# A change to a kernel

A Trainium2 kernel in raw Bass. Each change is traced through the code before it is run; then its result is given, and at the end why.

## The inputs

From the reference program:

~~~python
kernel_name = 'mk_perceiver_d2_seqx_r4_37ab73'
~~~

The reference program's inputs, by name, type and shape:

~~~text
x: float32 [16, 64, 256]
ctx_1024: float32 [16, 1024, 256]
mask_1x1xSxS2_bk0: bool [1, 1, 64, 1024]
L0_xattn_Wq: float32 [256, 256]
L0_xattn_bq: float32 [256]
L0_xattn_Wk: float32 [256, 256]
L0_xattn_bk: float32 [256]
L0_xattn_Wv: float32 [256, 256]
L0_xattn_bv: float32 [256]
L0_xattn_Wo: float32 [256, 256]
L0_xattn_bo: float32 [256]
L0_attn_Wq: float32 [1024, 256]
L0_attn_Wk: float32 [1024, 256]
L0_attn_Wv: float32 [1024, 256]
L0_attn_Wo: float32 [256, 1024]
L0_attn_q_gamma: float32 [64]
L0_attn_q_beta: float32 [64]
L0_attn_k_gamma: float32 [64]
L0_attn_k_beta: float32 [64]
L0_ffn_weights: float32 [256, 256]
L0_ffn_scale: float32 [256]
L0_ffn_bias: float32 [256]
L1_xattn_Wq: float32 [256, 256]
L1_xattn_bq: float32 [256]
L1_xattn_Wk: float32 [256, 256]
L1_xattn_bk: float32 [256]
L1_xattn_Wv: float32 [256, 256]
L1_xattn_bv: float32 [256]
L1_xattn_Wo: float32 [256, 256]
L1_xattn_bo: float32 [256]
L1_attn_ln1_g: float32 [256]
L1_attn_ln1_b: float32 [256]
L1_attn_ln2_g: float32 [256]
L1_attn_ln2_b: float32 [256]
L1_attn_rms_in_w: float32 [256]
L1_attn_Wq: float32 [256, 256]
L1_attn_Wk: float32 [256, 256]
L1_attn_Wv: float32 [256, 512]
L1_attn_conv_q_w: float32 [256, 4]
L1_attn_conv_k_w: float32 [256, 4]
L1_attn_conv_v_w: float32 [512, 4]
L1_attn_Wa: float32 [256, 4]
L1_attn_dt_bias: float32 [4]
L1_attn_A_log: float32 [4]
L1_attn_Wb: float32 [256, 4]
L1_attn_Wg: float32 [256, 512]
L1_attn_o_norm_w: float32 [128]
L1_attn_Wo: float32 [512, 256]
L1_attn_W2: float32 [256, 256]
L1_attn_b2: float32 [256]
L1_ffn_W1: float32 [8, 256, 1024]
L1_ffn_b1: float32 [8, 1024]
L1_ffn_W2: float32 [8, 1024, 256]
L1_ffn_b2: float32 [8, 256]
L1_ffn_Wr: float32 [256, 8]
L1_ffn_br: float32 [8]
~~~

## The kernel

This version passes the check below. Parts that the changes do not touch are left out, as marked.

~~~python
import concourse.bass as bass
from concourse import mybir
from contextlib import ExitStack, contextmanager
import numpy as np
F32 = mybir.dt.float32
BF16 = mybir.dt.bfloat16
U8 = mybir.dt.uint8
U32 = mybir.dt.uint32
ALU = mybir.AluOpType
ACT = mybir.ActivationFunctionType
AXX = mybir.AxisListType.X
P = 128
B, S, D = 16, 64, 256
SK = 1024
N = B * S
NT = N // P
KC = D // P
H, HD = 16, 16
KW, KM = 160, 128
NBLK, NMORE = SK // 32, (SK // 32 - 1) // (KW // 32)
KP = SK - 32 + KW
(SPAN_CNT, SPAN_ACT_R, SPAN_ENDS, SPAN_LOHI, SPAN_GAP, SPAN_LO32, SPAN_GE, SPAN_MORE, SPAN_T16, SPAN_ONEW, SPAN_STEPS,
 SPAN_LAST, SPAN_FLAGS, SPAN_WNUM, SPAN_WST) = 1, 2, 4, 6, 7, 8, 9, 10, 11, 12, 13, 14, 15, 16, 17
(CONST_ONES, CONST_EPS, CONST_PAD, CONST_INIT, CONST_ANYB, CONST_BVB, CONST_MW) = 1, 2, 3, 6, 7, 9, 10
SEEN_ROWS, SEEN_ANY, SEEN_ALL, SEEN_BIG = 1, 2, 3, 4
NU = 2 * NMORE + 2
T_HI, T_GE, T_U, T_NU, NTAB = NBLK, 2 * NBLK, 2 * NBLK + NMORE, 2 * NBLK + NMORE + NU, 2 * NBLK + NMORE + 2 * NU
HA, DA = 16, 64
QKV = HA * DA
# ... lines 30 to 36 stand in the diff
def _layout():
# ... lines 38 to 50 stand in the diff
    ROWS["_"] = (at, 0)
class Names:
    pass
_layout()
NCOLS, NROWS = COLS["_"][0], ROWS["_"][0]
@contextmanager
def stage_semaphores(nc):
    with ExitStack() as ctx:
        taken = []
        ctx.taken = taken
        yield ctx
    nc.clear_and_free_semaphores(taken)
    nc.all_engine_barrier()
def stage_semaphore(nc, ctx, name):
    ctx.taken.append(nc.alloc_semaphore(name))
# ... lines 66 to 71 left out
def ln_vector(dve, c, s, src, dst, w):
    HT = NT // 2
    for g in range(2):
        half = slice(HT * g, HT * g + HT)
        for t in range(HT * g, HT * g + HT):
            dve.bn_stats(w.st[:, t, :], src[:, t, :]).then_inc(s.stats, 1)
# ... lines 78 to 82 left out
    for g in range(2):
# ... lines 84 to 87 left out
        for t in range(HT * g, HT * g + HT):
            dve.tensor_scalar(dst[:, t, :], src[:, t, :], w.mv[:, t, 0:1], w.rs[:, t:t + 1],
# ... lines 90 to 95 left out
def xt_tensor(pe, c, s, src, banks, ready):
    for g in range(2):
        for k in range(KC):
            for t in range(4 * g, 4 * g + 4):
                if k == 0 and ready is not None:
                    pe.wait_ge(ready, t + 1)
                pe.transpose(banks[2 * g + k][:, (t - 4 * g) * P:(t - 4 * g + 1) * P],
                             src[:, t, k * P:(k + 1) * P], c.ident[:, :]).then_inc(s.tp, 1)
# ... lines 104 to 110 left out
def stage_abc(nc, c):
    with stage_semaphores(nc) as ctx:
        def sb(name, shape, dt=F32):
            return ctx.enter_context(nc.sbuf_tensor("a_" + name, shape, dt))
        def sem(name):
            return stage_semaphore(nc, ctx, "a_" + name)
        def sems(prefix, names):
            return {n: sem(prefix + n) for n in names.split()}
# ... lines 119 to 122 left out
        tab = sb("tab", [P, NTAB])
# ... lines 124 to 129 left out
        seen = sb("seen", [P, NBLK + 1])
        cnt = sb("cnt", [P, NBLK + 1])
# ... lines 132 to 136 left out
        ends = sb("ends", [P, 2, NBLK])
# ... lines 138 to 140 left out
        more = sb("more", [P, 1])
        last = sb("last", [P, 1])
# ... lines 143 to 200 left out
        zero = sb("zero", [P, WX])
        bank = [ctx.enter_context(nc.psum_tensor(f"a_bank{i}", [P, 512], F32)) for i in range(8)]
# ... lines 203 to 205 left out
        s_mask, s_tab, s_ident, s_wq, s_wk, s_wv, s_wo, s_rows, s_bw, s_cm, s_cw = (
            sem(n) for n in "mask tab ident wq wk wv wo rows b_weights causal c_weights".split())
        s_ct = [sem(f"ctx{g}") for g in range(4)]
        A0 = sems("a0_", "stats mv lnv rs xn tp xt")
        z = sems("", "const seen madd counts span actp actq acte qproj qbd0 qbd1 bvproj bvwo bo2 xbo")
        L = sems("l_", "ct ctfree qw mw wfree k kev v vev neg nm nmkept probs tp pt pv eof rfl t1 o l folded")
        Lsc = [sem(f"l_scores{j}") for j in range(4)]
        T = sems("s_", "k kev v vev neg nm probs tp pt pv lsum linv spr r t1 t2 ot oproj xout")
        Tsc = [sem(f"s_scores{j}") for j in range(4)]
        U = sems("b_", "wsum wmean wcent xtp xt qproj kproj vproj qsq ksq qss kss qln kln qrs krs qh kh v qtp ktp qt kt "
                       "scores masked av ot oproj xout")
        C = sems("c_", "sign binary scaled xtp xt proj biased clipped xout")
        NB, NC_, ND = (sems(f"n{s_}_", "stats mv lnv rs xn") for s_ in "bcd")
        W = sems("d_", "zero cleared loads fill out")
# ... lines 220 to 226 left out
        def _(sp):
# ... lines 228 to 230 left out
            sp.dma_start(c.ident[:, :], c.d["ident"]).then_inc(s_ident, 16)
# ... lines 232 to 256 left out
            for t, n in ((c.d_wq, "d_wq"), (c.d_wo, "d_wo")):
                sp.dma_start(t[:, :, :], c.d[n].rearrange("(k p) n -> p k n", p=P)).then_inc(W["loads"], 16)
            sp.wait_ge(z["qproj"], 4)
            sp.dma_start(dwk[:, :, :], c.d["d_wk"].rearrange("(k p) n -> p k n", p=P)).then_inc(W["loads"], 16)
            sp.wait_ge(T["k"], B - 1)
            sp.dma_start(dwv[:, :, :], c.d["d_wv"].rearrange("(k p) n -> p k n", p=P)).then_inc(W["loads"], 16)
            sp.wait_ge(T["oproj"], NT)
            for k in range(KC):
                sp.dma_start(ot[:, k, :, :], c.d["ctxt"][0:B, k * P:(k + 1) * P, 0:S].rearrange("b p n -> p b n")
                             ).then_inc(W["loads"], 16)
            sp.wait_ge(W["loads"], 96)
            sp.wait_ge(W["cleared"], 16)
# ... lines 269 to 275 left out
        def _(pool):
# ... lines 277 to 282 left out
            pool.wait_ge(z["seen"], SEEN_ANY)
            pool.tensor_copy(anyb[:, :], anyk[:, 0:1].to_broadcast([P, P])).then_inc(z["const"], 1)
            pool.wait_ge(s_ident, 64)
            for k in range(KC):
                pool.tensor_copy(bvb[:, k, :], c.col("a_bv", k).to_broadcast([P, P])).then_inc(z["const"], 1)
# ... lines 288 to 291 left out
            pool.tensor_copy(mw[:, :], madd[:, bass.ds(lo, KW)]).then_inc(z["const"], 1)
# ... lines 293 to 295 left out
            with pool.Fori(0, steps_) as i:
                at = start_of(pool, i // B)
                pool.wait_ge(L["wfree"], i + 1)
                pool.nop(nofuse=True)
                pool.tensor_copy(qw[:, :, :], qbd[:, :, bass.ds(i % B, 1), :].rearrange("p k b n -> p k (b n)")
                                 ).then_inc(L["qw"], 1)
                pool.tensor_copy(mwl[:, :], madd[:, bass.ds(at, KW)]).then_inc(L["mw"], 1)
            def spread(b):
# ... lines 304 to 306 left out
                for k in range(KC):
                    pool.tensor_tensor(
                        spr[:, b % 2, k, :, :, :],
                        linv[:, b % 2, :].rearrange("p (j k) -> p k j", k=KC)[:, k, :].unsqueeze(2).unsqueeze(3)
                        .to_broadcast([P, 4, 2, HD]),
                        hm[:, :].unsqueeze(1).unsqueeze(3).to_broadcast([P, 4, 2, HD]), ALU.mult).then_inc(T["spr"], 1)
# ... lines 313 to 315 left out
            pool.wait_ge(s_rows, 16)
            pool.wait_ge(z["bvwo"], 1)
            pool.tensor_tensor(bo2[:, :], bvwo[:, :], c.row("a_bo"), ALU.add).then_inc(z["bo2"], 1)
            pool.wait_ge(z["bo2"], 1)
            pool.wait_ge(A0["xn"], NT)
            for t in range(NT):
                pool.tensor_tensor(c.x[:, t, :], c.x[:, t, :], bo2[:, :], ALU.add).then_inc(z["xbo"], 1)
                if t < NT - 1:
                    spread(t + 2)
            for b in range(NT + 1, B):
                spread(b)
# ... lines 327 to 334 stand in the diff
            for k in range(KC):
                i = act.activation(pr[:, p, j, k, :], s_bank[j][:, k * KW:(k + 1) * KW], ACT.Exp,
                                   bias=nms[:, p, j, k:k + 1], accum_out=rsum[:, p, 2 * j + k:2 * j + k + 1])
            i.then_inc(out_sem, 1)
        def keys_out(act, p, out_sem):
            for k in range(KC):
                i = act.activation(ks[:, p, k, :], k_bank[:, k * KW:(k + 1) * KW], ACT.Identity, bias=c.col("a_bk", k))
            i.then_inc(out_sem, 1)
        def values_out(act, p, out_sem):
            act.activation(vs[:, p, :], v_bank[:, 0:D + S], ACT.Copy).then_inc(out_sem, 1)
        @block.scalar
        def _(act):
            act.dma_start(mask32[:, :], c.d["mask2"]).then_inc(s_mask, 16)
            act.dma_start(tab[:, :], c.d["a_tab"]).then_inc(s_tab, 16)
            act.preload_act_table_set("natural_log_exp_and_others")
            def rstd(N_, var, lv, rs, n):
                act.wait_ge(N_["mv"], n)
                act.activation(lv, var, ACT.Ln, bias=eps[:, 0:1]).then_inc(N_["lnv"], 1)
# ... lines 353 to 365 left out
            with act.Fori(0, count_of(act)) as i:
                act.wait_ge(L["k"], i + 1)
                act.nop(nofuse=True)
                keys_out(act, 0, L["kev"])
                act.wait_ge(L["v"], i + 1)
                act.nop(nofuse=True)
# ... lines 372 to 376 left out
            def x_out(dst, src, tp, done, n):
                act.wait_ge(tp, n)
                act.activation(dst.rearrange("p k n -> p (k n)"), src, ACT.Copy).then_inc(done, 1)
# ... lines 380 to 409 left out
            def roots(g, ready, mid, done, t):
                act.wait_ge(ready, t + 1)
                act.activation(lss[:, g, :], ss[:, g, :], ACT.Ln, scale=1.0 / DA, bias=eps[:, 0:1]).then_inc(mid, 1)
                act.wait_ge(mid, t + 1)
                act.activation(rss[:, g, :], lss[:, g, :], ACT.Exp, scale=-0.5).then_inc(done, 1)
            def turned(dst, banks, ready, done, gname, bname, t):
                act.wait_ge(ready, t + 1)
                for i in range(2):
                    a = act.activation(dst[:, 4 * i:4 * i + 4, :].rearrange("p a n -> p (a n)"), banks[i][:, :],
                                       ACT.Identity, scale=c.col(gname, 0), bias=c.col(bname, 0))
                a.then_inc(done, 1)
            def fill_out(i):
                act.wait_ge(W["fill"], i + 1)
                src = q_banks[i % 2][:, :]
                if i < 4:
                    act.activation(c.dk[:, i // 2, (i % 2) * 512:(i % 2 + 1) * 512], src, ACT.Identity,
                                   bias=c.col("d_bk", i // 2)).then_inc(W["out"], 1)
                    return
                if i == 4:
                    act.wait_ge(W["zero"], 3)
# ... lines 430 to 434 left out
                a.then_inc(W["out"], 1)
# ... lines 436 to 477 left out
        def _(dve):
# ... lines 479 to 492 left out
            dve.tensor_reduce(seen[:, 0:NBLK], mu8.rearrange("p (r n) -> p r n", n=32), AXX, ALU.max).then_inc(z["seen"], 1)
            dve.wait_ge(z["seen"], SEEN_ROWS)
            dve.reduce_max(anyk[:, :], seen[:, 0:NBLK], AXX).then_inc(z["seen"], 1)
            dve.wait_ge(z["seen"], SEEN_ANY)
            dve.tensor_scalar(seen[:, NBLK:NBLK + 1], anyk[:, :], -1.0, 1.0, ALU.mult, ALU.add).then_inc(z["seen"], 1)
            dve.tensor_scalar(bigk[:, :], anyk[:, :], BIG, None, ALU.mult).then_inc(z["seen"], 1)
# ... lines 499 to 501 left out
            dve.tensor_copy(cnt[:, :], v_bank[:, 0:NBLK + 1]).then_inc(z["span"], 1)
            dve.wait_ge(z["span"], SPAN_CNT)
            dve.tensor_scalar(act_r[:, :], cnt[:, 0:NBLK], cnt[:, NBLK:NBLK + 1], 0.5, ALU.add, ALU.is_ge).then_inc(z["span"], 1)
            dve.wait_ge(s_tab, 16)
            dve.wait_ge(z["span"], SPAN_ACT_R)
            dve.scalar_tensor_tensor(ends[:, 0, :], act_r[:, :], -2.0 * NBLK, tab[:, T_HI:T_HI + NBLK], ALU.mult, ALU.add).then_inc(z["span"], 1)
            dve.tensor_tensor(ends[:, 1, :], act_r[:, :], tab[:, 0:NBLK], ALU.mult).then_inc(z["span"], 1)
            dve.wait_ge(z["span"], SPAN_ENDS)
            dve.tensor_reduce(lohi[:, 0:1], ends[:, 0, :], AXX, ALU.min).then_inc(z["span"], 1)
            dve.tensor_reduce(lohi[:, 1:2], ends[:, 1, :], AXX, ALU.max).then_inc(z["span"], 1)
# ... lines 512 to 515 left out
            dve.tensor_scalar(ge[:, :], tab[:, T_GE:T_GE + NMORE], gap[:, 0:1], None, ALU.is_le).then_inc(z["span"], 1)
            dve.wait_ge(z["span"], SPAN_GE)
            dve.reduce_sum(more[:, :], ge[:, :], AXX).then_inc(z["span"], 1)
# ... lines 519 to 522 left out
            dve.scalar_tensor_tensor(steps[:, :], more[:, :], 32.0, t16[:, :], ALU.mult, ALU.add).then_inc(z["span"], 1)
            dve.tensor_scalar(last[:, :], more[:, :], 2.0, 1.0, ALU.mult, ALU.add).then_inc(z["span"], 1)
            dve.wait_ge(z["span"], SPAN_ONEW)
            dve.tensor_scalar(flags[:, :], tab[:, T_U:T_U + NU], more[:, 0:1], onew[:, 0:1], ALU.is_gt, ALU.max).then_inc(z["span"], 1)
            dve.wait_ge(z["span"], SPAN_LAST)
            dve.scalar_tensor_tensor(wnum[:, :], tab[:, T_NU:T_NU + NU], last[:, 0:1], tab[:, T_U:T_U + NU], ALU.add, ALU.min).then_inc(z["span"], 1)
            dve.wait_ge(z["span"], SPAN_WNUM)
            dve.wait_ge(z["span"], SPAN_LO32)
            dve.tensor_scalar(wst[:, :], wnum[:, :], float(KW), lo32[:, 0:1], ALU.mult, ALU.add).then_inc(z["span"], 1)
# ... lines 532 to 539 left out
            dve.wait_ge(z["seen"], SEEN_BIG)
# ... lines 541 to 552 left out
            def turned_out(g, src, done):
                a, n = 4 * g, 4 if g < 2 else 2
                dve.tensor_copy(pt[:, a:a + n, :].rearrange("p a n -> p (a n)"), src[:, 0:n * P]).then_inc(done, 1)
# ... lines 556 to 559 left out
            with dve.Fori(0, count_of(dve)) as i:
# ... lines 561 to 575 left out
                dve.tensor_tensor(eof[:, :], c.eo[:, :], fl.to_broadcast([P, 2]), ALU.mult).then_inc(L["eof"], 1)
# ... lines 577 to 580 left out
                dve.tensor_tensor(rfl[:, :], rsum[:, 0, :], fl.to_broadcast([P, 8]), ALU.mult).then_inc(L["rfl"], 1)
# ... lines 582 to 604 left out
            def finish_(b):
                rl = o_bank[:, 256:384].rearrange("p (k s) -> p k s", k=KC)
                o2 = o_bank[:, 0:256].rearrange("p (k e s) -> p k e s", k=KC, e=2)
                if b:
                    dve.wait_ge(T["pv"], 4 * b)
                    dve.scalar_tensor_tensor(t1[:, :, :], o2[:, :, 0, :], c.eo[:, 0:1], oacc[:, b, :, :], ALU.mult,
                                             ALU.add).then_inc(T["t1"], 1)
                    dve.wait_ge(T["t1"], b)
                    dve.scalar_tensor_tensor(t2[:, :, :], o2[:, :, 1, :], c.eo[:, 1:2], t1[:, :, :], ALU.mult,
                                             ALU.add).then_inc(T["t2"], 1)
                    dve.wait_ge(T["t2"], b)
                dve.wait_ge(T["r"], 2 * b + 2)
                dve.tensor_tensor(ot[:, :, b, :], t2[:, :, :] if b else oacc[:, 0, :, :], rl, ALU.mult).then_inc(T["ot"], 1)
            def turned(b, g):
                dve.wait_ge(T["tp"], 3 * (b - 1) + g + 1)
                turned_out(g, t_bank, T["pt"])
            def add(t, src):
                dve.wait_ge(z["xbo"], t + 1)
                dve.wait_ge(T["oproj"], t + 1)
                dve.tensor_tensor(c.x[:, t, :], c.x[:, t, :], src[:, 0:D], ALU.add).then_inc(T["xout"], 1)
                dve.wait_ge(T["xout"], t + 1)
                stats(NB, t, t + 1)
            def center(i, part):
# ... lines 628 to 634 left out
                dve.tensor_tensor(wp, wp, mp.unsqueeze(2).to_broadcast([P, 8, DA]), ALU.add).then_inc(U["wcent"], 1)
# ... lines 636 to 680 left out
            for t in range(NT + 2):
# ... lines 682 to 700 left out
                if 0 < t <= NT:
                    xs = c.x[:, t - 1, :]
                    dve.wait_ge(U["oproj"], t)
                    dve.tensor_tensor(xs, xs, k_banks[0][:, 0:D], ALU.add).then_inc(U["xout"], 1)
                    dve.wait_ge(U["xout"], t)
                    stats(NC_, t - 1, t)
                if t > 1:
                    u = t - 2
                    dve.wait_ge(C["proj"], u + 1)
                    dve.tensor_tensor(y[:, :], k_banks[1][:, 0:D], c.row("c_scale"), ALU.mult).then_inc(C["scaled"], 1)
                    dve.wait_ge(C["scaled"], u + 1)
                    dve.tensor_tensor(y[:, :], y[:, :], c.row("c_bias"), ALU.add).then_inc(C["biased"], 1)
# ... lines 713 to 722 left out
        def _(pe):
# ... lines 724 to 772 left out
            def turn(p, g, done, dst):
                if g < 2:
                    for jj in range(2):
                        for k in range(KC):
                            m = pe.transpose(dst[:, (2 * jj + k) * P:(2 * jj + k + 1) * P], pr[:, p, 2 * g + jj, k, 0:KM],
                                             c.ident[:, :])
                else:
                    for k in range(KC):
                        for j in range(4):
                            m = pe.matmul(dst[32 * j:32 * j + 32, k * P:(k + 1) * P], pr[:, p, j, k, KM:KW], c.ident[:, :],
                                          start=True, stop=True, tile_position=(0, 32 * j), skip_group_check=True)
                m.then_inc(done, 1)
# ... lines 785 to 1064 left out
def stage_kit(nc, ctx, tag, banks=True):
    def sb(name, shape, dt=F32):
        return ctx.enter_context(nc.sbuf_tensor(f"{tag}_{name}", shape, dt))
    def sem(name):
        return stage_semaphore(nc, ctx, f"{tag}_{name}")
    def sems(names):
        return {n: sem(n) for n in names.split()}
    bank = [ctx.enter_context(nc.psum_tensor(f"{tag}_bank{i}", [P, 512], F32)) for i in range(8)] if banks else None
    return sb, sem, sems, bank
def stage_d(nc, c):
    with stage_semaphores(nc) as ctx:
        sb, sem, sems, _ = stage_kit(nc, ctx, "d", banks=False)
        ps = c.ps
        bank = [ps[:, i * 512:(i + 1) * 512] for i in range(8)]
# ... lines 1079 to 1088 left out
        sh = sb("sh", [P, 2, 512])
# ... lines 1090 to 1137 left out
        def _(act):
# ... lines 1139 to 1154 left out
            def turned(t, r):
                act.wait_ge(z["tp"], 2 * t + r + 1)
                if t:
                    act.wait_ge(z["pv"], t)
                act.activation(pt[:, r, :, :].rearrange("p a n -> p (a n)"), bank[4], ACT.Copy).then_inc(z["pt"], 1)
# ... lines 1160 to 1211 left out
        def _(dve):
# ... lines 1213 to 1227 left out
            for t in range(NT + 3):
# ... lines 1229 to 1236 left out
                    dve.scalar_tensor_tensor(h[:, u % 2, :], h0[:, u % 2, :], rms[:, u % 2:u % 2 + 1], c.row("e_rms"),
                                             ALU.mult, ALU.mult).then_inc(z["h"], 1)
                if 1 < t < NT + 2:
                    u = t - 2
                    xs = c.x[:, u, :]
# ... lines 1242 to 1263 left out
        def _(pe):
# ... lines 1265 to 1293 left out
            def turn(t, r):
                pe.wait_ge(z["normed"], 2 * t + r + 1)
                pe.wait_ge(z["pt"], 2 * t + r)
                for i in range(2):
                    for k in range(KC):
                        at = slice((2 * i + k) * P, (2 * i + k + 1) * P)
                        m = pe.transpose(bank[4][:, at], pr[:, t % 2, r, at], c.ident[:, :])
                m.then_inc(z["tp"], 1)
# ... lines 1302 to 1375 left out
def stage_e(nc, c):
    with stage_semaphores(nc) as ctx:
        sb, sem, sems, _ = stage_kit(nc, ctx, "e", banks=False)
        ps = c.ps
        bank = [ps[:, i * 512:(i + 1) * 512] for i in range(8)]
# ... lines 1381 to 1384 left out
        wqkv, wab, wg, wo, w2 = c.e_wqkv, c.e_wab, c.e_wg, c.e_wo, c.e_w2
# ... lines 1386 to 1394 left out
        u, re, nabs, ex, zz, z2, po, sp, dec, bk, rq2 = (
# ... lines 1396 to 1440 left out
            pool.tensor_tensor(u[:, :, :], u[:, :, :], c.row("e_dt").unsqueeze(1).to_broadcast([P, NT, HG]), ALU.add
                               ).then_inc(z["u"], 1)
# ... lines 1443 to 1501 left out
                pool.tensor_tensor(c.x[:, t, :], c.x[:, t, :], x1[:, t, :], ALU.add).then_inc(z["xs"], 1)
        @block.scalar
        def _(act):
# ... lines 1505 to 1527 left out
            def rows_out(src):
# ... lines 1529 to 1607 left out
            act.activation(osd[:, :], oss[:, :], ACT.Sqrt, scale=1.0 / VD, bias=eps[:, 0:1]).then_inc(z["osd"], 1)
# ... lines 1609 to 1614 left out
            for t in range(NT):
                act.wait_ge(z["b2"], t + 1)
                act.activation(xn[:, t, :], h[:, t, :], ACT.Gelu).then_inc(z["gel"], 1)
        @block.vector
        def _(dve):
# ... lines 1620 to 1622 left out
            def conv(i):
                m = MS[i]
                at = 1024 * (i if i < 4 else 2 + i % 2)
                src = ps[:, at:at + 1024].rearrange("p (b s) -> p b s", s=S)
# ... lines 1627 to 1631 left out
                    a = dve.scalar_tensor_tensor(o_[:, :, back:S], src[:, :, 0:S - back], c.col("e_cw", 4 * m + 3 - back),
                                                 o_[:, :, back:S], ALU.mult, ALU.add)
# ... lines 1634 to 1656 left out
            def turned(g, n):
                dve.wait_ge(z["x"], n)
                dve.transpose(octet(xT, g), octet(x_, g)).then_inc(z["xt"], 1)
            dve.wait_ge(z["lc"], 2)
            dve.tensor_tensor(xT[:, :, :], lc[:, :, :], mt[:, 0:1, :].to_broadcast([P, NB, 32]), ALU.mult).then_inc(z["xt0"], 1)
# ... lines 1662 to 1689 left out
            for i, t in enumerate(VT):
                dve.wait_ge(z["vt"], i + 1)
                dve.tensor_tensor(bv[:, t, :, :], bank[t].rearrange("p (h n) -> p h n", n=VD),
                                  beta[:, t, :].unsqueeze(2).to_broadcast([P, HG, VD]), ALU.mult).then_inc(z["bv"], 1)
# ... lines 1694 to 1704 left out
            for t in range(NT):
                dve.tensor_tensor(de[:, t, :, :], bank[t].rearrange("p (h n) -> p h n", n=VD),
                                  ors[:, 4 * t:4 * t + 4].unsqueeze(2).to_broadcast([P, HG, VD]), ALU.mult).then_inc(z["on"], 1)
# ... lines 1708 to 1719 left out
                dve.tensor_tensor(h[:, t, :], bank[4 + t // 2][:, (t % 2) * D:(t % 2 + 1) * D], c.row("e_w2b"),
                                  ALU.add).then_inc(z["b2"], 1)
            for t in range(NT):
                dve.wait_ge(z["gel"], t + 1)
                dve.wait_ge(z["xs"], t + 1)
                dve.tensor_tensor(c.x[:, t, :], c.x[:, t, :], xn[:, t, :], ALU.add).then_inc(z["xout"], 1)
        @block.tensor
        def _(pe):
# ... lines 1728 to 1767 left out
            def inner(first, at, r, done):
                for t in range(NT):
                    for b2 in range(2):
                        for cc in range(2):
                            tok = slice(t * P + b2 * S, t * P + b2 * S + S)
                            col = at + S * (2 * t + cc)
# ... lines 1774 to 1880 left out
            for t in range(NT):
                pe.wait_ge(l2.xt, 4)
                for kk in range(KC):
                    i = pe.matmul(bank[4 + t // 2][:, (t % 2) * D:(t % 2 + 1) * D], ht[:, kk, t * P:(t + 1) * P], w2[:, kk, :],
# ... lines 1885 to 1887 left out
def stage_f(nc, c, out):
    with stage_semaphores(nc) as ctx:
        sb, sem, sems, bank = stage_kit(nc, ctx, "f")
        FC = F // P
        slots = c.slots
        xb = sb("xb", [P, NT, WX])
        xn = xb[:, :, 0:D]
        xt = sb("xt", [P, KC, N])
        w1 = sb("w1", [P, E, KC, F])
        w2 = sb("w2", [P, E, FC, D])
        wr = sb("wr", [P, KC, E])
        before = sb("before", [P, P])
        ones = sb("ones", [P, P])
        tab = sb("tab", [P, E + E * NT + E * E])
        iota = tab[:, 0:E]
        over = tab[:, E:E + E * NT].rearrange("p (e k) -> p e k", e=E)
        prior = tab[:, E + E * NT:].rearrange("p (e f) -> p e f", e=E)
        lg, sh, ex, eq, cand, hot, posm, posh = (sb(n, [P, NT, E]) for n in "lg sh ex eq cand hot posm posh".split())
        mx, se, ix, pos = (sb(n, [P, NT]) for n in "mx se ix pos".split())
        run = sb("run", [P, NT + 1, E])
        cmp_ = sb("cmp", [P, E, NT])
        more, cnt, first = (sb(n, [P, E]) for n in "more cnt first".split())
# ... lines 1910 to 1925 stand in the diff
            eng.wait_ge(z["ends"], 2)
            at = 0
            for e in range(E):
                end = eng.value_load(ends[0:1, e:e + 1], min_val=e + 1, max_val=MAXT)
                with eng.Fori(at, end) as i:
                    body(e, i)
                at = end
            return at
        @block.sync
        def _(sp):
            sp.dma_start(wr[:, :, :], c.d["f_wr"].rearrange("(k p) n -> p k n", p=P)).then_inc(z["small"], 16)
            sp.dma_start(before[:, :], c.d["before"]).then_inc(z["small"], 16)
            sp.dma_start(ones[:, :], c.d["ones"]).then_inc(z["small"], 16)
            sp.dma_start(tab[:, :], c.d["f_tab"]).then_inc(z["small"], 16)
            sp.dma_start(ids[:, :], c.d["f_ids"]).then_inc(z["ids"], 16)
            for e in range(E):
                if e > 1:
                    sp.wait_ge(s_w[e - 2], 32)
                if e == 3:
                    sp.wait_ge(z["scattered"], 16 * NT)
                sp.dma_start(w1[:, e, :, :], c.d["f_w1"][e, :, :].rearrange("(k p) n -> p k n", p=P)).then_inc(s_w[e], 16)
                sp.dma_start(w2[:, e, :, :], c.d["f_w2"][e, :, :].rearrange("(k p) n -> p k n", p=P)).then_inc(s_w[e], 16)
        @block.gpsimd
        def _(pool):
            for t in range(NT):
                pool.tensor_copy(xb[:, t, D:2 * D], c.x[:, t, :]).then_inc(z["xcopy"], 1)
            pool.wait_ge(z["ids"], 16)
            pool.tensor_copy(xb[:, :, WX - 1:WX].bitcast(U32).rearrange("p t n -> p (t n)"), ids[:, :]).then_inc(z["xcopy"], 1)
            pool.wait_ge(z["xcopy"], NT + 1)
            pool.wait_ge(z["rse"], 1)
            pool.wait_ge(z["posi"], 1)
# ... lines 1957 to 1978 stand in the diff
        @block.scalar
        def _(act):
            ln_scalar(act, s, c.w)
            xt_scalar(act, s, bank, xt)
            act.wait_ge(z["sh"], NT)
# ... lines 1984 to 2002 stand in the diff
            ln_vector(dve, c, s, c.x, xn, c.w)
            dve.wait_ge(z["logits"], 1)
            dve.tensor_tensor(lg[:, :, :], bank[4][:, 0:64].rearrange("p (t n) -> p t n", n=E),
                              c.row("f_br").unsqueeze(1).to_broadcast([P, NT, E]), ALU.add).then_inc(z["lg"], 1)
            dve.wait_ge(z["lg"], 1)
            dve.reduce_max(mx[:, :], lg[:, :, :], AXX).then_inc(z["mx"], 1)
            dve.wait_ge(z["mx"], 1)
            for t in range(NT):
                dve.tensor_scalar(sh[:, t, :], lg[:, t, :], mx[:, t:t + 1], None, ALU.subtract).then_inc(z["sh"], 1)
            dve.wait_ge(z["sh"], NT)
            dve.tensor_scalar(eq[:, :, :], sh[:, :, :], 0.0, -float(E), ALU.is_ge, ALU.mult).then_inc(z["eq"], 1)
            dve.wait_ge(z["eq"], 1)
            dve.wait_ge(z["small"], 64)
            dve.tensor_tensor(cand[:, :, :], eq[:, :, :], iota.unsqueeze(1).to_broadcast([P, NT, E]), ALU.add
                              ).then_inc(z["cand"], 1)
            dve.wait_ge(z["cand"], 1)
            dve.tensor_reduce(ix[:, :], cand[:, :, :], AXX, ALU.min).then_inc(z["ix"], 1)
            dve.wait_ge(z["ix"], 1)
            dve.tensor_tensor(hot[:, :, :], cand[:, :, :], ix[:, :].unsqueeze(2).to_broadcast([P, NT, E]),
                              ALU.is_equal).then_inc(z["hot"], 1)
            dve.memset(run[:, 0, :], 0.0).then_inc(z["run"], 1)
            dve.wait_ge(z["ex"], 1)
            dve.reduce_sum(se[:, :], ex[:, :, :], AXX).then_inc(z["se"], 1)
            dve.wait_ge(z["se"], 1)
            dve.reciprocal(xb[:, :, 2 * D:2 * D + 1].rearrange("p t n -> p (t n)"), se[:, :]).then_inc(z["rse"], 1)
            dve.wait_ge(z["tot"], 1)
            for t in range(NT):
                dve.wait_ge(z["run"], t + 1)
                dve.tensor_tensor(run[:, t + 1, :], run[:, t, :], bank[5][:, E * t:E * t + E], ALU.add).then_inc(z["run"], 1)
            dve.wait_ge(z["run"], NT + 1)
            dve.tensor_tensor(cmp_[:, :, :], run[:, NT, :].unsqueeze(2).to_broadcast([P, E, NT]), over,
                              ALU.is_gt).then_inc(z["cmp"], 1)
            dve.tensor_tensor(posm[:, :, :], run[:, 0:NT, :], bank[4][:, 64:128].rearrange("p (t n) -> p t n", n=E),
                              ALU.add).then_inc(z["posa"], 1)
            dve.wait_ge(z["cmp"], 1)
            dve.reduce_sum(more[:, :], cmp_[:, :, :], AXX).then_inc(z["more"], 1)
            dve.wait_ge(z["more"], 1)
            dve.tensor_scalar(cnt[:, :], more[:, :], 1.0, None, ALU.add).then_inc(z["cnt"], 1)
            dve.wait_ge(z["cnt"], 1)
            dve.tensor_tensor(pri[:, :, :], cnt[:, :].unsqueeze(1).to_broadcast([P, E, E]), prior, ALU.mult).then_inc(z["pri"], 1)
            dve.wait_ge(z["pri"], 1)
            dve.reduce_sum(first[:, :], pri[:, :, :], AXX).then_inc(z["first"], 1)
            dve.wait_ge(z["first"], 1)
            dve.wait_ge(z["posa"], 1)
            dve.scalar_tensor_tensor(posm[:, :, :], first[:, :].unsqueeze(1).to_broadcast([P, NT, E]), float(P),
                                     posm[:, :, :], ALU.mult, ALU.add).then_inc(z["posb"], 1)
            dve.wait_ge(z["posb"], 1)
            dve.tensor_tensor(posh[:, :, :], posm[:, :, :], hot[:, :, :], ALU.mult).then_inc(z["posh"], 1)
            dve.wait_ge(z["posh"], 1)
            dve.reduce_sum(pos[:, :], posh[:, :, :], AXX).then_inc(z["pos"], 1)
            dve.wait_ge(z["pos"], 1)
# ... lines 2054 to 2079 stand in the diff
            pe.wait_ge(z["small"], 64)
            for t in range(NT):
                pe.wait_ge(s.xt, 2 * (t // 4) + 2)
                for kk in range(KC):
                    m = pe.matmul(bank[4][:, E * t:E * t + E], xt[:, kk, t * P:(t + 1) * P], wr[:, kk, :],
                                  start=(kk == 0), stop=(kk == KC - 1))
            m.then_inc(z["logits"], 1)
            pe.wait_ge(z["lg"], 1)
            pe.wait_ge(z["hot"], 1)
            hv = hot[:, :, :].rearrange("p t e -> p (t e)")
# ... lines 2090 to 2129 stand in the diff
        c.xn = sb("xnorm", [P, NT, D])
        c.ident = sb("ident", [P, P])
        c.identb = sb("identb", [P, P], BF16)
        c.eo = sb("evenodd", [P, 2])
        c.cols = sb("cols", [P, NCOLS])
        c.rows = sb("rows", [P, NROWS])
        c.w = Names()
        c.w.st = sb("ln_st", [P, NT, 6])
        c.w.mv = sb("ln_mv", [P, NT, 2])
        c.w.ve = sb("ln_ve", [P, NT])
        c.w.sd = sb("ln_sd", [P, NT])
        c.w.rs = sb("ln_rs", [P, NT])
        c.col = lambda n, i: c.cols[:, COLS[n][0] + i:COLS[n][0] + i + 1]
        c.row = lambda n, i=0, m=None: c.rows[:, ROWS[n][0] + i:ROWS[n][0] + i + (m or ROWS[n][1])]
        with ExitStack() as held_d:
            def sb_d(name, shape, dt=F32):
                return held_d.enter_context(nc.sbuf_tensor(name, shape, dt))
            c.dk = sb_d("d_k", [P, KC, N])
            c.dv = sb_d("d_v", [P, NT, 2, D])
            c.d_wq, c.d_wo = sb_d("d_wq", [P, KC, D]), sb_d("d_wo", [P, KC, D])
            with ExitStack() as held:
                c.b_weights = [held.enter_context(nc.sbuf_tensor(f"b_{n}", [P, k, m], F32)) for n, k, m in (
                    ("wq", KC, QKV), ("wk", KC, QKV), ("wv", KC, QKV), ("wo", QKV // P, D))]
                stage_abc(nc, c)
            c.ps = held_d.enter_context(nc.psum_tensor("de_ps", [P, 4096], F32))
            c.xl = sb_d("e_xl", [P, NT, D])
            c.ht = sb_d("e_ht", [P, KC, N])
# ... lines 2157 to 2164 left out
def kernel(**inputs):
    import numpy as _np
    import concourse.bacc as _bacc
    import ml_dtypes as _ml
    from concourse import mybir as _mybir
    from concourse.bass_utils import run_bass_kernel_spmd as _run
    a = {k: _np.asarray(v) for k, v in inputs.items()}
    col = lambda v: v.reshape(-1, P).T
    mask = _np.ascontiguousarray(a["mask_1x1xSxS2_bk0"][0, 0]).view(_np.uint32)
    cw = _np.concatenate([a["L1_attn_conv_q_w"], a["L1_attn_conv_k_w"], a["L1_attn_conv_v_w"]])
    cols = _np.concatenate(
        [col(a["L0_xattn_bq"]), col(a["L0_xattn_bk"]), col(a["L0_xattn_bv"])]
        + [_np.concatenate([a[n]] * 2).reshape(P, 1) for n in ("L0_attn_q_gamma", "L0_attn_q_beta", "L0_attn_k_gamma",
# ... lines 2178 to 2187 stand in the diff
    even = (part // HD % 2 == 0)
    i2 = _np.tile(_np.eye(S, dtype=_np.float32), (2, 1))
# ... lines 2190 to 2196 stand in the diff
        "ctxt": _np.pad(a["ctx_1024"].transpose(0, 2, 1), ((0, 0), (0, 0), (0, KP - SK))),
        "mask2": _np.concatenate([mask, mask]),
        "cols": cols, "rows": rows,
        "ident": eye, "identb": eye.astype(_ml.bfloat16),
        "a_tab": _np.tile(_np.concatenate([_np.arange(NBLK), _np.arange(NBLK) + 2 * NBLK,
                                           KW // 32 * (1 + _np.arange(NMORE)), _np.arange(NU), -_np.arange(NU)]
                                          ).astype(_np.float32), (P, 1)),
        "half": _np.stack([part < S, part >= S], 1).astype(_np.float32),
        "half32": _np.pad(_np.stack([part < S, part >= S], 1), ((0, 0), (0, 30))).astype(_np.float32),
        "evenodd": _np.stack([even, ~even], 1).astype(_np.float32),
        "a_wq": a["L0_xattn_Wq"], "a_wk": a["L0_xattn_Wk"], "a_wv": a["L0_xattn_Wv"], "a_wo": a["L0_xattn_Wo"],
        "b_wq": a["L0_attn_Wq"].T, "b_wk": a["L0_attn_Wk"].T, "b_wv": a["L0_attn_Wv"].T, "b_wo": a["L0_attn_Wo"].T,
        "causal": _np.tile(_np.triu(_np.ones((S, S))), (2, 1)).astype(_np.float32),
        "c_w": a["L0_ffn_weights"].T,
        "d_wq": a["L1_xattn_Wq"].T, "d_wk": a["L1_xattn_Wk"].T, "d_wv": a["L1_xattn_Wv"].T, "d_wo": a["L1_xattn_Wo"].T,
        "d_masks": _np.concatenate([part[:, None] // HD == _np.arange(P // HD),
                                    part[:, None] // S == _np.arange(2)], axis=1).astype(_np.float32),
        "causalb": _np.tile(_np.triu(_np.full((S, S), -1e30), 1), (2, 1)).astype(_ml.bfloat16),
        "e_wqkv": _np.concatenate([a["L1_attn_Wq"], a["L1_attn_Wk"], a["L1_attn_Wv"]], axis=1),
        "e_wg": a["L1_attn_Wg"], "e_wab": _np.concatenate([a["L1_attn_Wa"], a["L1_attn_Wb"]], axis=1),
        "e_wo": a["L1_attn_Wo"], "e_w2": a["L1_attn_W2"],
        "i2": i2, "i2z": i2 * (_np.arange(S) > 0).astype(_np.float32),
        "levels": _np.tile(_np.stack(levels, 1), (4, 1, 1)).astype(_np.float32),
        "f_w1": a["L1_ffn_W1"], "f_w2": a["L1_ffn_W2"], "f_wr": a["L1_ffn_Wr"],
        "before": _np.triu(_np.ones((P, P)), 1).astype(_np.float32), "ones": _np.ones((P, P), _np.float32),
        "f_ids": _np.arange(N, dtype=_np.uint32).reshape(NT, P).T,
        "f_tab": _np.tile(tab.astype(_np.float32), (P, 1)),
# ... lines 2224 to 2226 left out
    for name, v in arrays.items():
        v = _np.ascontiguousarray(v)
        ins["in_" + name] = v
        d[name] = nc.dram_tensor("in_" + name, v.shape, _mybir.dt.from_np(v.dtype), kind="ExternalInput").ap()
    out = nc.dram_tensor("out_0_dram", (N, D), _mybir.dt.float32, kind="ExternalOutput").ap()
    build(nc, d, out)
    r = _run(nc, [ins], core_ids=[0])
    return _np.asarray(r.results[0]["out_0_dram"]).reshape(B, S, D)
~~~

## The check

Each version is built for the chip and then run in the instruction-level simulator with its race detector on. The run must end, and the outputs must be finite and agree with the reference within bounds. A version can fail by a data race, a semaphore race, a deadlock, NaN or inf, wrong values, a read of memory that it has not written, or a refusal by the build. The simulator fills memory that was never written with NaN and refuses most reads of bytes that still belong to an earlier tile. The race detector takes semaphore waits and drains, with what follows from them, as order. Queue order serves between TensorE's matmuls and transposes, except in the row-tile case below; on another engine it does not order a compute instruction's write after an earlier compute instruction's read, whatever the distance. It also counts as data races, when nothing orders them, two engines on one PSUM bank and 32-partition quadrant, reads included; two matmuls from different row tiles of one tiling mode into one bank and quadrant; and two Pool instructions in which different Q7 cores both read or both write the same 16 partitions, the cores being counted from each operand's start partition. A wait on an engine's compute instruction covers its earlier compute instructions. Most reads of SBUF or PSUM bytes last written under another tensor's name are refused, padding included.

## Change 1, to the kernel above

~~~diff
--- before.py
+++ after.py
@@ -30,7 +30,10 @@
 HG, KD, VD = 4, 64, 128
 E, F = 8, 1024
 BIG = 1.0e9
-MAXT = E - 1 + N // P
+TH = 96
+TS = 2 * TH
+MAXT = E + (N - E) // TS
+SLOTS = (MAXT + 1) * TS
 AB = 128
 WX = 2 * D + 2
 COLS, ROWS = {}, {}
@@ -38,13 +41,13 @@
     at = 0
     for name, n in (("a_bq", 2), ("a_bk", 2), ("a_bv", 2), ("b_qg", 1), ("b_qb", 1), ("b_kg", 1), ("b_kb", 1),
                     ("d_bq", 2), ("d_bk", 2), ("d_bv", 2), ("e_g2", 2), ("e_b2", 2),
-                    ("e_cw", 32), ("f_b1", 64)):
+                    ("e_cw", 32), ("f_b1", 64), ("f_b2", 16)):
         COLS[name] = (at, n)
         at += n
     COLS["_"] = (at, 0)
     at = 0
     for name, n in (("a_bo", 256), ("c_scale", 256), ("c_bias", 256), ("d_bo", 256), ("e_g1", 256), ("e_b1", 256),
-                    ("e_rms", 256), ("e_w2b", 256), ("e_on", 128), ("e_dt", 4), ("e_alog", 4), ("f_b2", 2048),
+                    ("e_rms", 256), ("e_w2b", 256), ("e_on", 128), ("e_dt", 4), ("e_alog", 4),
                     ("f_br", 8)):
         ROWS[name] = (at, n)
         at += n
@@ -327,8 +330,8 @@
             pool.memset(zero[:, 0:WX - 1], 0.0).then_inc(W["zero"], 1)
             pool.memset(zero[:, WX - 1:WX].bitcast(U32), N).then_inc(W["zero"], 1)
             pool.wait_ge(W["zero"], 2)
-            pool.dma_start(c.slots[:, :].rearrange("(p a) d -> p a d", a=MAXT + 1),
-                           zero[:, :].unsqueeze(1).to_broadcast([P, MAXT + 1, WX])).then_inc(W["cleared"], 16)
+            pool.dma_start(c.slots[:, :].rearrange("(p a) d -> p a d", a=SLOTS // P),
+                           zero[:, :].unsqueeze(1).to_broadcast([P, SLOTS // P, WX])).then_inc(W["cleared"], 16)
             pool.wait_ge(T["ot"], B)
             pool.memset(c.dv[:, :, :, :], 0.0).then_inc(W["zero"], 1)
         def exps(act, j, p, out_sem):
@@ -1910,16 +1913,17 @@
         pri = sb("pri", [P, E, E])
         posi = sb("posi", [P, NT], U32)
         ends = sb("ends", [1, E + 1], mybir.dt.int32)
-        xs = sb("xs", [P, WX])
-        xk = sb("xk", [P, 2, D + 2])
-        row = sb("row", [P, 1], U32)
+        xs = sb("xs", [P, 2, D])
+        xk = sb("xk", [P, 2, 2, D + 2])
+        row = sb("row", [P, 2], U32)
         ids = sb("ids", [P, NT], U32)
-        xts = sb("xts", [P, 2, KC, P])
-        hb = sb("hb", [P, FC, P])
-        yb = sb("yb", [P, D])
+        xts = sb("xts", [P, 2, KC, TS])
+        hb = sb("hb", [P, FC, TS])
+        yt = sb("yt", [P, KC, TS])
+        yb = sb("yb", [P, 2, D])
         s = ln_sems(sem, "ln")
-        z = sems("small ids xcopy kept row rows_out logits lg mx sh ex se rse eq cand ix hot rank tot run cmp more cnt pri first posa "
-                 "posb posh pos posi ends scattered xs xst xts hid act ypr yb2 yb stored")
+        z = sems("small ids xcopy row rows_out logits lg mx sh ex se rse eq cand ix hot rank tot run cmp more cnt pri first posa "
+                 "posb posh pos posi ends scattered xs xst xts hid act ypr yt ytp yb stored xk")
         s_w = [sem(f"w{e}") for e in range(E)]
         block = ctx.enter_context(nc.Block())
         def tiles(eng, body):
@@ -1957,22 +1961,18 @@
             for t in range(NT):
                 pool.indirect_dma_start(slots, bass.IndirectOffsetOnAxis(ap=posi[:, t:t + 1], axis=0),
                                         xb[:, t, :], None).then_inc(z["scattered"], 16)
-            pool.wait_ge(z["xs"], 16)
-            pool.tensor_copy(xk[:, 0, :], xs[:, D:WX]).then_inc(z["kept"], 1)
             def write(e, i):
-                pool.wait_ge(z["xs"], i * 16 + 32)
+                pool.wait_ge(z["xk"], i * 16 + 16)
                 pool.nop(nofuse=True)
-                pool.tensor_copy(xk[:, bass.ds((i + 1) % 2, 1), :].rearrange("p b n -> p (b n)"), xs[:, D:WX]).then_inc(z["kept"], 1)
-                pool.wait_ge(z["kept"], i + 1)
-                pool.nop(nofuse=True)
-                pool.tensor_copy(row[:, :], xk[:, bass.ds(i % 2, 1), D + 1:D + 2].bitcast(U32).rearrange("p b n -> p (b n)")
+                pool.tensor_copy(row[0:TH, :], xk[0:TH, bass.ds(i % 2, 1), :, D + 1:D + 2].bitcast(U32).rearrange("p b j n -> p (b j n)")
                                  ).then_inc(z["row"], 1)
                 pool.wait_ge(z["row"], i + 1)
                 pool.wait_ge(z["yb"], i + 2)
                 pool.nop(nofuse=True)
-                pool.indirect_dma_start(out, bass.IndirectOffsetOnAxis(ap=row[:, 0:1], axis=0), yb[:, :], None,
-                                        bounds_check=N - 1, oob_is_err=False).then_inc(z["stored"], 16)
-                pool.wait_ge(z["stored"], i * 16 + 16)
+                for j in range(2):
+                    pool.indirect_dma_start(out, bass.IndirectOffsetOnAxis(ap=row[0:TH, j:j + 1], axis=0), yb[0:TH, j, :], None,
+                                            bounds_check=N - 1, oob_is_err=False).then_inc(z["stored"], 16)
+                pool.wait_ge(z["stored"], i * 32 + 32)
                 pool.nop(nofuse=True)
                 pool.sem_inc(z["rows_out"], 1)
             tiles(pool, write)
@@ -1984,19 +1984,28 @@
             act.activation(ex[:, :, :], sh[:, :, :], ACT.Exp).then_inc(z["ex"], 1)
             act.sem_inc(z["act"], 4)
             act.sem_inc(z["rows_out"], 1)
+            act.preload_act_table_set("gelu_and_others")
             act.wait_ge(z["scattered"], 16 * NT)
-            act.dma_start(xs[:, :], slots[0:P, :]).then_inc(z["xs"], 16)
+            act.dma_start(xs[0:TH, :, :], slots[0:TS, 0:D].rearrange("(j p) n -> p j n", p=TH)).then_inc(z["xs"], 16)
+            act.dma_start(xk[0:TH, 0, :, :], slots[0:TS, D:WX].rearrange("(j p) n -> p j n", p=TH)).then_inc(z["xk"], 16)
             def hidden(e, i):
-                act.wait_ge(z["xst"], i + 1)
-                act.wait_ge(z["kept"], i + 1)
-                act.nop(nofuse=True)
-                act.dma_start(xs[:, :], slots[bass.ds(i * P + P, P), :]).then_inc(z["xs"], 16)
                 for m in range(FC):
                     act.wait_ge(z["hid"], i * FC + (m + 1))
-                    act.activation(hb[:, m, :], bank[m % 4][:, 0:P], ACT.Gelu, bias=c.col("f_b1", e * FC + m)
+                    act.activation(hb[:, m, :], bank[m % 4][:, 0:TS], ACT.Gelu, bias=c.col("f_b1", e * FC + m)
                                    ).then_inc(z["act"], 1)
+                    if m == 3:
+                        act.wait_ge(z["xst"], i + 1)
+                        act.wait_ge(z["yb"], i + 1)
+                        act.wait_ge(z["row"], i + 1)
+                        act.wait_ge(z["xk"], i * 16 + 16)
+                        act.nop(nofuse=True)
+                        act.dma_start(xs[0:TH, :, :], slots[bass.ds(i * TS + TS, TS), 0:D].rearrange("(j p) n -> p j n", p=TH)
+                                      ).then_inc(z["xs"], 16)
+                        act.dma_start(xk[0:TH, bass.ds((i + 1) % 2, 1), :, :].rearrange("p b j n -> p (b j) n"),
+                                      slots[bass.ds(i * TS + TS, TS), D:WX].rearrange("(j p) n -> p j n", p=TH)).then_inc(z["xk"], 16)
             end = tiles(act, hidden)
             act.wait_ge(z["xs"], end * 16 + 16)
+            act.wait_ge(z["xk"], end * 16 + 16)
             act.nop(nofuse=True)
         @block.vector
         def _(dve):
@@ -2054,26 +2063,35 @@
             dve.tensor_copy(posi[:, :], pos[:, :]).then_inc(z["posi"], 1)
             dve.tensor_tensor(ends[:, 0:E], first[0:1, :], cnt[0:1, :], ALU.add).then_inc(z["ends"], 1)
             dve.memset(ends[:, E:E + 1], 0).then_inc(z["ends"], 1)
-            def turned(i, slot):
-                dve.wait_ge(z["xst"], i + 1)
-                dve.tensor_copy(xts[:, slot, :, :].rearrange("p k n -> p (k n)"), bank[4][:, 0:D]).then_inc(z["xts"], 1)
+            turned_x = bank[4][:, 0:KC * TS]
+            dve.memset(yt[:, :, :], 0.0).then_inc(z["yt"], 1)
             dve.wait_ge(z["xst"], 1)
-            dve.tensor_copy(xts[:, 0, :, :].rearrange("p k n -> p (k n)"), bank[4][:, 0:D]).then_inc(z["xts"], 1)
-            dve.sem_inc(z["yb"], 1)
+            dve.tensor_copy(xts[:, 0, :, :].rearrange("p k n -> p (k n)"), turned_x).then_inc(z["xts"], 1)
+            def finish_(i):
+                dve.wait_ge(z["ytp"], i + 1)
+                dve.wait_ge(z["rows_out"], i)
+                dve.nop(nofuse=True)
+                dve.wait_ge(z["xk"], i * 16)
+                dve.nop(nofuse=True)
+                kept = xk[0:TH, bass.ds((i + 1) % 2, 1), :, :].rearrange("p b j n -> p (b j) n")
+                for j in range(2):
+                    k = kept[:, j, :]
+                    m = dve.scalar_tensor_tensor(yb[0:TH, j, :], bank[6][0:TH, j * D:(j + 1) * D], k[:, D:D + 1], k[:, 0:D],
+                                                 ALU.mult, ALU.add)
+                m.then_inc(z["yb"], 1)
             def out_(e, i):
+                finish_(i)
                 dve.wait_ge(z["xst"], i + 2)
-                dve.tensor_scalar(xts[:, bass.ds((i + 1) % 2, 1), :, :].rearrange("p b k n -> p (b k n)"), bank[4][:, 0:D],
+                dve.nop(nofuse=True)
+                dve.tensor_scalar(xts[:, bass.ds((i + 1) % 2, 1), :, :].rearrange("p b k n -> p (b k n)"), turned_x,
                                   1.0, None, ALU.mult).then_inc(z["xts"], 1)
                 dve.wait_ge(z["ypr"], i + 1)
-                dve.wait_ge(z["rows_out"], i + 1)
-                dve.tensor_tensor(yb[:, :], bank[5][:, 0:D], c.row("f_b2", e * D, D), ALU.add).then_inc(z["yb2"], 1)
-                dve.wait_ge(z["yb2"], i + 1)
-                dve.wait_ge(z["kept"], i + 1)
                 dve.nop(nofuse=True)
-                kept = xk[:, bass.ds(i % 2, 1), :].rearrange("p b n -> p (b n)")
-                dve.scalar_tensor_tensor(yb[:, :], yb[:, :], kept[:, D:D + 1], kept[:, 0:D], ALU.mult, ALU.add
-                                         ).then_inc(z["yb"], 1)
-            tiles(dve, out_)
+                for d in range(KC):
+                    m = dve.tensor_scalar(yt[:, d, :], bank[5][:, d * TS:(d + 1) * TS], c.col("f_b2", e * KC + d), None, ALU.add)
+                m.then_inc(z["yt"], 1)
+            end = tiles(dve, out_)
+            finish_(end)
         @block.tensor
         def _(pe):
             xt_tensor(pe, c, s, xn, bank, s.xn)
@@ -2090,40 +2108,55 @@
             pe.matmul(bank[4][:, 64:128], before[:, :], hv, start=True, stop=True)
             pe.matmul(bank[5][:, 0:64], ones[:, :], hv, start=True, stop=True).then_inc(z["tot"], 1)
             pe.wait_ge(z["posa"], 1)
-            def turn():
+            def turn(src):
                 for k in range(KC):
-                    m = pe.transpose(bank[4][:, k * P:(k + 1) * P], xs[:, k * P:(k + 1) * P], c.ident[:, :])
+                    for j in range(2):
+                        m = pe.transpose(bank[4][:, k * TS + j * TH:k * TS + j * TH + TH], src[:, j, k * P:(k + 1) * P],
+                                         c.ident[0:TH, 0:TH])
                 m.then_inc(z["xst"], 1)
+            def turn_out(i):
+                pe.wait_ge(z["yt"], i + 1)
+                pe.wait_ge(z["yb"], i)
+                pe.nop(nofuse=True)
+                for j in range(2):
+                    for d in range(KC):
+                        m = pe.transpose(bank[6][0:TH, j * D + d * P:j * D + (d + 1) * P], yt[:, d, j * TH:(j + 1) * TH], c.ident[:, :])
+                m.then_inc(z["ytp"], 1)
             pe.wait_ge(z["xs"], 16)
-            turn()
-            seen = [0]
+            turn(xs[0:TH, :, :])
             def tile(e, i):
                 pe.wait_ge(z["xts"], i + 1)
                 for m in range(FC):
                     pe.wait_ge(z["act"], i * FC + (m + 1))
                     for kk in range(KC):
-                        j = pe.matmul(bank[m % 4][:, 0:P], w1[:, e, kk, m * P:(m + 1) * P],
+                        j = pe.matmul(bank[m % 4][:, 0:TS], w1[:, e, kk, m * P:(m + 1) * P],
                                       xts[:, bass.ds(i % 2, 1), kk, :].rearrange("p b n -> p (b n)"),
                                       start=(kk == 0), stop=(kk == KC - 1))
                     j.then_inc(z["hid"], 1)
-                    if m == 3:
+                    if m == 1:
+                        turn_out(i)
+                for d in range(KC):
+                    for m in range(FC):
+                        if d == 0:
+                            pe.wait_ge(z["act"], i * FC + (m + 5))
+                        j = pe.matmul(bank[5][:, d * TS:(d + 1) * TS], w2[:, e, m, d * P:(d + 1) * P], hb[:, m, :],
+                                      start=(m == 0), stop=(m == FC - 1))
+                    if d == 0:
                         pe.wait_ge(z["xs"], i * 16 + 32)
-                        turn()
-                pe.wait_ge(z["yb"], i + 1)
-                for m in range(FC):
-                    pe.wait_ge(z["act"], i * FC + (m + 5))
-                    j = pe.matmul(bank[5][:, 0:D], hb[:, m, :], w2[:, e, m, :], start=(m == 0), stop=(m == FC - 1))
+                        pe.nop(nofuse=True)
+                        turn(xs[0:TH, :, :])
                 j.then_inc(z["ypr"], 1)
             def body(e, i):
                 pe.wait_ge(s_w[e], 32)
                 tile(e, i)
-            tiles(pe, body)
+            end = tiles(pe, body)
+            turn_out(end)
 def build(nc, d, out):
     ctx = ExitStack()
     with ctx:
         c = Names()
         c.d = d
-        c.slots = nc.dram_tensor("slots", ((MAXT + 1) * P, WX), F32, kind="Internal").ap()
+        c.slots = nc.dram_tensor("slots", (SLOTS, WX), F32, kind="Internal").ap()
         def sb(name, shape, dt=F32):
             return ctx.enter_context(nc.sbuf_tensor(name, shape, dt))
         c.x = sb("x", [P, NT, D])
@@ -2178,10 +2211,10 @@
                                                                "L0_attn_k_beta")]
         + [col(a["L1_xattn_bq"]), col(a["L1_xattn_bk"]), col(a["L1_xattn_bv"]), col(a["L1_attn_ln2_g"]),
            col(a["L1_attn_ln2_b"]), cw.reshape(8, P, 4).transpose(1, 0, 2).reshape(P, 32),
-           a["L1_ffn_b1"].reshape(64, P).T], axis=1)
+           a["L1_ffn_b1"].reshape(64, P).T, a["L1_ffn_b2"].reshape(16, P).T], axis=1)
     rows = _np.concatenate([a[n].ravel() for n in (
         "L0_xattn_bo", "L0_ffn_scale", "L0_ffn_bias", "L1_xattn_bo", "L1_attn_ln1_g", "L1_attn_ln1_b",
-        "L1_attn_rms_in_w", "L1_attn_b2", "L1_attn_o_norm_w", "L1_attn_dt_bias", "L1_attn_A_log", "L1_ffn_b2",
+        "L1_attn_rms_in_w", "L1_attn_b2", "L1_attn_o_norm_w", "L1_attn_dt_bias", "L1_attn_A_log",
         "L1_ffn_br")])
     part = _np.arange(P)
     eye = _np.eye(P, dtype=_np.float32)
@@ -2190,7 +2223,7 @@
     s_, t_ = _np.arange(S)[:, None], _np.arange(S)[None, :]
     s_, t_ = s_[:32], t_[:, :32]
     levels = [(s_ // (2 * n) == t_ // (2 * n)) & (s_ // n % 2 == 0) & (t_ // n % 2 == 1) for n in (1, 2, 4, 8, 16)] + [s_ == t_]
-    tab = _np.concatenate([_np.arange(E), _np.tile(P * _np.append(_np.arange(1, NT), N), E),
+    tab = _np.concatenate([_np.arange(E), _np.tile(TS * _np.append(_np.arange(1, NT), N), E),
                            _np.tril(_np.ones((E, E)), -1).ravel()])
     arrays = {
         "x": a["x"].reshape(N, D),
~~~

### Trace

1. The hunks, in diff order.
 - Constants: TH = 96, TS = 192, MAXT = 8 + 1016 // 192 = 13, SLOTS = 14 * 192 = 2688.
 - `f_b2` moves from ROWS (2048 columns) to COLS (16 columns).
 - The clearing DMA of `c.slots` uses SLOTS // P = 21 rows per partition.
 - Stage f tensors: `xs` [P,2,D], `xk` [P,2,2,D+2], `row` [P,2], wider `xts` and `hb`, new `yt`, `yb` [P,2,D]. Semaphores `kept` and `yb2` go; `yt`, `ytp` and `xk` come.
 - Pool `write`: two indirect stores per tile, with `stored` counted by 32.
 - Activation: loads `xs` and `xk` directly from `slots`, prefetching at m == 3.
 - Vector: `yt` memset, `finish_(i)` on the previous tile, bias added into `yt`.
 - TensorE: `turn` through bank 4, `turn_out` through bank 6, second layer transposed in bank 5.
 - Host: `f_b2` columns and thresholds `TS * ...` in `tab`.

2. Sizes. 2688 / 128 = 21 exactly, so the clear covers all slots. Can the tile count pass 13? An expert with c >= 1 takes at most 1 + (c-1)/192 tiles and an empty one takes 1, so at worst the total is 8 + floor(1023/192) = 13. The prefetch after the last tile reads up to row 14 * 192 = 2688, in bounds. SBUF grows by about 7.6 KiB in stage f while `rows` shrinks by 8 KiB. Bank 5 uses 384 columns and bank 6 uses 512, each within one 2 KiB bank.

3. Slot positions. `more` now counts thresholds of 192, so `first[e]` counts preceding tiles of 192 rows. Tile i is read from `slots[bass.ds(i * TS + TS, TS), ...]` one trip early, so it starts at 192*i. Where are tokens scattered? The unchanged vector line is `scalar_tensor_tensor(posm[:, :, :], first[:, :]..., float(P), posm[:, :, :], ALU.mult, ALU.add)`. The multiplier stays 128, and no hunk covers that line. Hunk offsets confirm this: 1984 -> 1984 gains 9 lines, and the next is 2054 -> 2063. With first[1] = 1, expert 1 starts at slot 128, inside expert 0's tile 0..191. Those tokens go through expert 0's weights. An expert 0 count between 129 and 192 also overwrites, or is overwritten by, expert 1's rows. This is a definite numerical fault, seen when outputs are compared, and lost rows may leave `out` rows unwritten.

4. Vector prologue and trip 0. `yt` is memset, giving yt = 1; `xts[:, 0]` is copied after xst >= 1. Then `tiles(dve, out_)` enters with i = 0, and `out_` first calls `finish_(0)`. Its waits are `z["ytp"], 1`, `z["rows_out"], 0` and `z["xk"], 0`. The last two hold at once.
 The PE side: trip 0 runs `turn_out(0)` at m == 1, with yt >= 1 and yb >= 0 met. It transposes the zeroed `yt` into `bank[6][0:TH, ...]`, so bank 6 is written.

5. What does `finish_(0)` read from `xk`? `kept = xk[0:TH, bass.ds((i + 1) % 2, 1), :, :]` gives half 1. The operands are `k[:, D:D + 1]` as scalar and `k[:, 0:D]` as addend. Who wrote half 1?
 - The initial load writes half 0: `act.dma_start(xk[0:TH, 0, :, :], ...)`.
 - The only other writer is the prefetch, whose half at trip 0 is (0+1)%2 = 1. It comes after `act.wait_ge(z["yb"], i + 1)`, that is yb >= 1.
 - The old `dve.sem_inc(z["yb"], 1)` is removed, so the first `yb` increment is the one attached to the last instruction of `finish_(0)` itself.
 So the write of half 1 always follows the read.

6. Is there an earlier initialiser of `xk`? The stage f bodies are printed or in the diff for sync, gpsimd and scalar. Sync loads wr, before, ones, tab, ids, w1 and w2; gpsimd writes xb and row; scalar writes only the halves above. Vector memsets `run`, `ends` and `yt`, not `xk`. The helper calls `ln_vector`, `ln_scalar` and `xt_scalar` are given no `xk`. `xk` is a fresh stage tensor, so bytes below it, if ever written, were written under another name. The zero bank 6 product does not mask the read: both scalar and addend come from unwritten bytes. The resulting `yb` would be overwritten by `finish_(1)` before pool's `yb >= 2` store, but the read has already executed.

7. Later trips of the handshake. At i = 1, `finish_(1)` reads half 0 after xk >= 16, properly loaded. At i = 5 it reads half 0 with xk >= 80, while the trip-5 prefetch, also to half 0, waits yb >= 6. With end = 13, the final `finish_(13)` reads half 0, tile 12's data. `row` waits protect pool's read before reuse: trip i+1 overwrites half i%2 only after row >= i+2. These close.

8. Could a deadlock come before the read? For trip 0, PE needs xts >= 1 and act >= 1, 2; act starts at 4, and xts = 1 from the prologue. So ytp reaches 1 without `yb`. Activation then waits yb >= 1, supplied by `finish_(0)`, and row >= 1, supplied by pool after xk >= 16. PE's `xs` wait follows the prefetch. At trip i, pool's store i needs yb >= i+2 from the next `finish_`, which needs rows_out >= i+1. That equals the initial 1 plus i finished stores. No cycle.

9. Bank ownership. Bank 4 is rewritten after xts >= i+1, hence after its vector copy. Bank 6 waits yb >= i. Bank 5 at trip i is preceded by `turn_out(i)`'s yt >= i+1, which follows vector's bias reads of trip i-1. The 96-row transposes use `ident[0:TH, 0:TH]`, matching K = 96, and outputs starting at partition 0. `xk` DMAs share one semaphore, but each waits for the preceding full multiple of 16, as the Trainium skill's DMA page on why a DMA increments by 16 requires. These close.

10. Ranking. Step 5 is certain on every schedule: the first `finish_` reads `xk` half 1 before any write, and the write is gated on that read. Step 3 would give wrong results, but mostly emerges at the final comparison; colliding scatter rows could conceivably be reported earlier, depending on the drawn routing. The forecast is a refused read of unwritten or foreign bytes at `finish_(0)`, with NaN on the way as the nearest alternative label.

Verdict before the run: it reads memory that it has not written, or goes out of bounds (chance of passing: 2 in 100).

### Result

The version failed with a data race.

~~~text
RaceCondition: Single-core race (core 0)
WRITE(slots) without proper synchronization with prior op WRITE(slots) that updates f_scattered to 16, but this WRITE only waited on f_scattered >= 0 since its last clear or decrement (9 increments before that are not counted). Both are SDMA packets (numbered per (queue, engine) ring, over the whole run, in the order their producers registered them): prior is packet #1 on SWDGE queue 0 (qPoolDynamic) engine 6; current is packet #6 on SWDGE queue 0 (qPoolDynamic) engine 8: different SDMA engines of one queue, and nothing but a waited semaphore orders packets across engines. Remedy: wait the ear [cut]
Prior Instruction I-7889 :  PL DMACopy out=[dt.float32@slots_set:[[514, 2688], [1, 514]]] in=[dt.float32@f_xb_set:[[4112, 128], [1, 514]], dt.uint32@f_posi_set:[[8, 128], [1, 1]], R[Pool_last_index_7887]] queue=qPoolDynamic mode=Copy oob_is_err=True cce_op=AluOpType.bypass single_packet=False ant_dge_precooked=False  update:S[f_scattered]+=16
Current Instruction I-7904 :  PL DMACopy out=[dt.float32@slots_set:[[514, 2688], [1, 514]]] in=[dt.float32@f_xb_set+2570:[[4112, 128], [1, 514]], dt.uint32@f_posi_set+5:[[8, 128], [1, 1]], R[Pool_last_index_7902]] queue=qPoolDynamic mode=Copy oob_is_err=True cce_op=AluOpType.bypass single_packet=False ant_dge_precooked=False  update:S[f_scattered]+=16
~~~

## Trying a fix

Step 3 found it: `posm` still multiplies `first` by `float(P)`, so 192-row tiles start 128 apart. Scatters I-7889 (t = 0) and I-7904 (offset 2570, t = 5) thus share a `slots` row. `float(TS)` separates them. Step 5's unwritten half of `xk` is zeroed too.

~~~diff
--- before.py
+++ after.py
@@ -2054,5 +2054,5 @@
             dve.wait_ge(z["first"], 1)
             dve.wait_ge(z["posa"], 1)
-            dve.scalar_tensor_tensor(posm[:, :, :], first[:, :].unsqueeze(1).to_broadcast([P, NT, E]), float(P),
+            dve.scalar_tensor_tensor(posm[:, :, :], first[:, :].unsqueeze(1).to_broadcast([P, NT, E]), float(TS),
                                      posm[:, :, :], ALU.mult, ALU.add).then_inc(z["posb"], 1)
             dve.wait_ge(z["posb"], 1)
@@ -2065,4 +2065,5 @@
             dve.memset(ends[:, E:E + 1], 0).then_inc(z["ends"], 1)
             turned_x = bank[4][:, 0:KC * TS]
+            dve.memset(xk[0:TH, 1, :, :], 0.0)
             dve.memset(yt[:, :, :], 0.0).then_inc(z["yt"], 1)
             dve.wait_ge(z["xst"], 1)
~~~

With stride 192 every expert's ranks stay inside its own tiles, so scattered rows are distinct and below 2688. The `xk` memset precedes the counted `yt` memset, and `finish_(0)` waits `ytp`, which follows `yt`, so its read is ordered and defined; the prefetch into that half waits `yb`. No space is added. The remaining risk is an unseen fault in the dynamic trips that the scatter race hid. Chance of passing: 82 in 100.

The patched version passed the check.

The pass confirms the two hunks together; neither ran alone, so that the `xk` memset was needed is not proven, and the patched version was not run on a chip. It cures the fault: rows become distinct, no order is added among the scatters, and 192-row tiles stay. The cause says "192-row tiles start 128 apart"; tiles are read at `i * TS + TS`, 192 apart, and only the scatter's bases were spaced by 128.

## Why change 1 failed

The deciding rule is in the message: packets on different SDMA engines of one queue are not ordered by being on that queue; to order these scatters takes a wait or an explicit drain between them. The scatters into `slots` wait for none of one another, so they need distinct rows. Before the change, thresholds and stride were both 128, which kept them apart.

A second rule covers `xk`: for most reads, the vector read in `finish_(0)` among them, memory must be written before its first read, even where the result is later overwritten. By the code, the prefetch into half 1 follows `finish_(0)`, which reads it.

A chip would be harmed. The Trainium skill's DMA page says that nothing orders DMAs across the engines, and where two tokens share a row at least one of them is lost, whichever write lands last. A wait between the scatters would order the writes but would not save that token. Rows placed by a stride of 128 but read by one of 192 also meet the wrong weights.

The trace in hindsight. Step 10 went wrong. It ranked step 5 first, as "certain on every schedule", and said that step 3 "mostly emerges at the final comparison". Step 3 had the cause, including the row that "overwrites, or is overwritten by" another's. It never asked what ordered those two writes: the printed loop issues `indirect_dma_start(slots, ...)` with no wait between scatters.

Order was printed too. `finish_(0)` needs `ytp`, which needs `xts`, `xst` and `xs`, and `xs` is loaded only after `act.wait_ge(z["scattered"], 16 * NT)`. The scatters therefore come before the `xk` read. With 1024 tokens over eight experts the mean is 128, so a count above 128 was to be expected.

Step 3 also overstated one point: with `first[1]` = 1, only expert 1's ranks 0 to 63 lie in tile 0; later ranks fall in later tiles.

Step 5's unwritten read stands by the code, but no run showed it: the failing run reported the scatters, and the patched version zeroes that half.

To carry over. When a change alters a tile's row count, check every place that turns tile numbers into rows, the scatter's stride included. If rows can collide between DMAs with no wait between them, forecast a data race at the scatter before any later read.
